# A change to a kernel

A Trainium2 kernel in raw Bass. Each change is traced through the code before it is run; then its result is given, and at the end why.

## The inputs

From the reference program:

~~~python
kernel_name = 'mk_decoder_preln_d1_seqx_r8_de60f3'
~~~

The reference program's inputs, by name, type and shape:

~~~text
x: float32 [8, 128, 256]
ctx_512: float32 [8, 128, 64]
L0_attn_Wq: float32 [256, 2048]
L0_attn_Wk: float32 [256, 2048]
L0_attn_Wv: float32 [256, 2048]
L0_attn_Wo: float32 [2048, 256]
L0_attn_betas: float32 [1, 16, 1, 128]
L0_xattn_Wq: float32 [256, 256]
L0_xattn_Wkv_expand: float32 [512, 64]
L0_xattn_Wout: float32 [256, 256]
L0_ffn_gate_kernel: float32 [256, 8]
L0_ffn_w0_kernel: float32 [8, 256, 512]
L0_ffn_w1_kernel: float32 [8, 256, 512]
L0_ffn_wo_kernel: float32 [8, 512, 256]
~~~

## The kernel

This version passes the check below. Parts that the changes do not touch are left out, as marked.

~~~python
from contextlib import ExitStack
import concourse.bass as bass
from concourse import mybir
F32 = mybir.dt.float32
F32R = mybir.dt.float32r
BF16 = mybir.dt.bfloat16
F16 = mybir.dt.float16
I32 = mybir.dt.int32
U32 = mybir.dt.uint32
ALU = mybir.AluOpType
ACT = mybir.ActivationFunctionType
AX = mybir.AxisListType
P = 128
BANK = 512
B, S, D = 8, 128, 256
KD = D // P
H, DK, SEG = 16, 128, 64
L = 64
NE = 8
HB = 4
# ... lines 21 to 30 left out
class Core:
    def __init__(self, nc, ctx):
# ... lines 33 to 55 left out
        self.tile_start = self.sb("e_tile_start", [P, TILES + 1], F32)
        self.spare_row = self.sb("e_spare_row", [P, TILES], F32)
        self.pick_no = self.sb("e_pick_no", [P, PICKS], F32)
        self.ones = self.sb("e_ones", [P, P], BF16)
        self.before = self.sb("e_before", [P, P], BF16)
# ... lines 61 to 63 left out
    def sem(self, name):
        return self.ctx.enter_context(self.nc.semaphore(name))
# ... lines 66 to 92 left out
def attention_phase(c, x, betas_t, wqk, wv, wo, ctx_t, xwq_t, xwkv_t, xwout_t, gate_w):
# ... lines 94 to 141 left out
    sem = c.sem
# ... lines 143 to 191 left out
    with nc.Block() as block:
        @block.sync
        def _(sp):
            xv = x.rearrange("b s d -> s b d")
            def load_qk(h, slot):
                sp.dma_start(qk_raw[:, slot, :], wqk[bass.ds(h, 1)].rearrange("a p n -> (a p) n")).then_inc(qk_loaded[slot], 16)
            def load_wv(g, slot):
                sp.dma_start(wv_raw[:, slot, :, :], wv[bass.ds(g, 1)].rearrange("a p (k n) -> (a p) k n", k=KD)).then_inc(wv_loaded[slot], 16)
            sp.dma_start(c.x_sb[:, 0:HB, :], xv[:, 0:HB, :]).then_inc(x_loaded[0], 16)
            sp.dma_start(c.x_sb[:, HB:B, :], xv[:, HB:B, :]).then_inc(x_loaded[1], 16)
# ... lines 202 to 205 left out
            for i in range(2):
                sp.dma_start(wo_raw[i].rearrange("p (h n) -> p h n", n=D),
                             wo[i * (H // 2):(i + 1) * (H // 2)].rearrange("h v n -> v h n")).then_inc(wo_loaded, 16)
            sp.dma_start(c.wq[:, :, :], xwq_t.rearrange("(k p) n -> p k n", p=P)).then_inc(cross_loaded, 16)
            sp.dma_start(c.wout[:, :, :], xwout_t.rearrange("(k p) n -> p k n", p=P)).then_inc(cross_loaded, 16)
            sp.dma_start(c.gate[:, :, :], gate_w.rearrange("(k p) e -> p k e", p=P)).then_inc(cross_loaded, 16)
            def step(s):
                if s.follows(2):
                    ahead = s.h + 2 if s.looped else (s.h + 2) % H
                    sp.wait_ge(qk_lo_ready, s.n + 1)
                    load_qk(ahead, s.j % 2)
                if s.member == 0 and s.follows(4):
                    sp.wait_ge(wv_lo_ready, s.pair + 1)
                    load_wv(s.next_pair(2), s.slot)
            head_steps(sp, step)
            sp.wait_ge(cross_loaded, 48)
        @block.gpsimd
        def _(pool):
# ... lines 224 to 242 left out
            def split_qk(n, slot):
                pool.wait_ge(qk_hi_ready, n + 1)
                pool.tensor_tensor(qk_lo[:, slot, :], qk_raw[:, slot, :], qk_hi[:, slot, :], ALU.subtract).then_inc(qk_lo_ready, 1)
            def split_wv(group, slot):
                pool.wait_ge(wv_hi_ready, group + 1)
                pool.tensor_tensor(wv_lo[:, slot, :, :], wv_raw[:, slot, :, :], wv_hi[:, slot, :, :],
                                   ALU.subtract).then_inc(wv_lo_ready, 1)
# ... lines 250 to 267 left out
            def router_constants(pool):
# ... lines 269 to 279 left out
                pool.tensor_scalar(c.tile_start[:, :], c.iota[:, 0:TILES + 1], float(P), None, ALU.mult).then_inc(consts, 1)
                pool.wait_ge(consts, 7)
                pool.tensor_scalar(c.spare_row[:, :], c.tile_start[:, 0:TILES], c.iota[:, P:P + 1], float(PICKS * P + 1),
                                   ALU.add, ALU.add).then_inc(consts, 1)
                pool.tensor_scalar(c.pick_no[:, :], c.tile_start[:, 0:PICKS], c.iota[:, P:P + 1], 1.0,
                                   ALU.add, ALU.add).then_inc(consts, 1)
# ... lines 286 to 291 left out
            def step(s):
                if quarter_at(s) is not None:
# ... lines 294 to 296 left out
                    pool.tensor_tensor(lo, raw, hi, ALU.subtract).then_inc(wo_lo_ready, 1)
# ... lines 298 to 422 left out
        def _(dve):
# ... lines 424 to 433 left out
            def normalise(half):
                some = slice(half * HB, (half + 1) * HB)
                dve.wait_ge(std_ready, half + 1)
                dve.reciprocal(c.rstd[:, some], c.std[:, some]).then_inc(ln_chain, 1)
                dve.wait_ge(ln_chain, 2 * half + 2)
                for b in range(half * HB, (half + 1) * HB):
                    dve.tensor_scalar(c.xn[:, b, :], c.x_sb[:, b, :], c.meanvar[:, b, 0:1], c.rstd[:, b:b + 1],
                                      ALU.subtract, ALU.mult).then_inc(xn_ready, 1)
            def transposed_x(half):
                for k in range(KD):
                    dve.wait_ge(xt_hi_ready, half * KD + k + 1)
                    hi, lo = (in_offsets(t[:, k, half * TOK:(half + 1) * TOK]) for t in (xt_hi, xt_lo))
                    dve.tensor_tensor(lo, in_rows(c.bank[4 + k]), hi, ALU.subtract).then_inc(xt_lo_ready, 1)
            def sigma_of(n):
                dve.wait_ge(expneg_ready, n + 1)
                dve.scalar_tensor_tensor(out=sigma[:, :, :, 0:SEG], in0=linear_in, scalar=1.0, in1=exp_neg[:, :, :, :],
                                         op0=ALU.add, op1=ALU.max).then_inc(sigma_ready, 1)
# ... lines 451 to 456 left out
            dve.tensor_scalar(gate_exp[:, :, :], gate_exp[:, :, :], 1.0, None, ALU.add).then_inc(gate_made, 1)
            dve.wait_ge(gate_made, 1)
            dve.reciprocal(gate[:, :, :], gate_exp[:, :, :]).then_inc(gate_made, 1)
            sigma_of(0)
            transposed_x(1)
            def step(s):
# ... lines 463 to 468 left out
                dve.tensor_tensor(shifted[:, :, :, :], soft_ps, row_max[:, :, :].unsqueeze(3).to_broadcast([P, HP, 2, SEG]),
                                  ALU.subtract).then_inc(shifted_ready, 1)
                dve.wait_ge(lin_done, s.n + 1)
                dve.tensor_reduce(sums[:, HB:HB + HP], lin_ps, AX.X, ALU.add)
                dve.wait_ge(probs_ready, s.n + 1)
                dve.tensor_reduce(sums[:, 0:HB], probs[:, :, :, :].rearrange("p j g t -> p (j g) t"), AX.X,
                                  ALU.add).then_inc(sums_ready, 1)
                dve.wait_ge(sums_ready, s.n + 1)
                dve.reciprocal(inv[:, :], sums[:, :]).then_inc(inv_ready, 1)
# ... lines 478 to 480 left out
                dve.tensor_tensor(weights[:, :, 1:3, :], probs[:, :, :, :],
                                  inv[:, 0:HB].rearrange("p (j g) -> p j g", j=HP).unsqueeze(3).to_broadcast([P, HP, 2, SEG]),
                                  ALU.mult)
                dve.tensor_tensor(weights[:, :, 0, :], lin_ps[:, :, 0:SEG],
                                  inv[:, HB:HB + HP].unsqueeze(2).to_broadcast([P, HP, SEG]), ALU.mult).then_inc(weights_ready, 1)
# ... lines 486 to 503 left out
            def split_qk(n, slot):
                dve.wait_ge(qk_hi_ready, n + 1)
                dve.tensor_tensor(qk_lo[:, slot, :], qk_raw[:, slot, :], qk_hi[:, slot, :], ALU.subtract).then_inc(qk_lo_ready, 1)
            def split_wv(group, slot):
                dve.wait_ge(wv_hi_ready, group + 1)
                dve.tensor_tensor(wv_lo[:, slot, :, :], wv_raw[:, slot, :, :], wv_hi[:, slot, :, :],
                                  ALU.subtract).then_inc(wv_lo_ready, 1)
            def add_memory(h, n):
                dve.wait_ge(att_ready, n * 2 + 2)
                out = att_of(h, 1)
                dve.scalar_tensor_tensor(out=out, in0=near_ps[:, :, 0, :], scalar=gate[:, 0, bass.ds(h, 1)],
                                         in1=out, op0=ALU.mult, op1=ALU.add).then_inc(memory_added, 1)
            def split_att(b):
# ... lines 517 to 524 left out
                dve.tensor_tensor(by_offset(att_lo, b), att_by_offset(b), by_offset(att_hi, b), ALU.subtract).then_inc(att_lo_ready, 1)
            def add_output(b):
                dve.wait_ge(out_done, b + 1)
                rows = c.x_sb[:, b, :]
                dve.tensor_tensor(rows, rows, o_ps[b % 2], ALU.add).then_inc(x_added, 1)
            def normalise_for_cross(batches, n):
# ... lines 531 to 540 left out
                dve.reciprocal(c.rstd[:, some], c.std[:, some]).then_inc(ln2_chain, 1)
                dve.wait_ge(ln2_chain, 2 * n + 2)
                for b in batches:
                    dve.tensor_scalar(c.xn[:, b, :], c.x_sb[:, b, :], c.meanvar[:, b, 0:1], c.rstd[:, b:b + 1],
                                      ALU.subtract, ALU.mult)
# ... lines 546 to 556 left out
        def _(pe):
# ... lines 558 to 565 left out
            def keep_busy(times):
                filled = sigma[:, :, :, :].rearrange("p a b t -> p (a b t)")
                for _ in range(times):
                    pe.matmul(c.bank[2][:, :], filled[:, 0:P], filled[:, 0:BANK], start=True, stop=True)
# ... lines 570 to 646 left out
            keep_busy(4)
            pe.wait_ge(consts_ready, 6)
            transpose_x(0)
            keep_busy(2)
# ... lines 651 to 657 left out
            def step(s):
# ... lines 659 to 686 left out
                cols = slice(s.member * DK, (s.member + 1) * DK)
                for b in range(HB):
                    far = pe.matmul(far_ps[:, b, :], v_sb[SEG:P, s.slot, b, cols], weights_t[SEG:P, b // 2, late_place(b), :],
# ... lines 690 to 692 left out
                    near = pe.matmul(near_ps[:, b, :, :], v_sb[0:SEG, s.slot, b, cols], weights_t[0:SEG, b // 2, both, :],
                                     start=True, stop=True)
                far.then_inc(far_done, 1)
                near.then_inc(near_done, 1)
                if not s.at(HALVES - 1, H - 1):
                    linear_scores(s.n + 1)
                if s.at(0, H - 1):
                    project(s.n + 2, 1, s.member, True)
                elif s.at(HALVES - 1, H - 1):
                    cross_products(range(6, 8))
                if s.at(s.half, H - 1):
                    output(s.half)
            head_steps(pe, step)
    phase.close()
NX, HD = 16, 16
M = 512
KM = M // P
# ... lines 710 to 715 stand in the diff
def cross_phase(c):
    nc = c.nc
    phase = ExitStack()
    def sb(name, shape, dt):
        return c.sb(name, shape, dt, phase)
    wq, wout, k_t, v_sb, mask, parity, consts = c.wq, c.wout, c.k_t, c.v, c.x_mask, c.parity, c.x_consts
    xn_t = sb("x_xn_t", [P, KD, B * S], F32)
    q_low = sb("x_q_low", [P, 2, B * S], F32)
    v_pad = sb("x_v_pad", [P, 2, NX, ROWG], F32)
    neg_max = sb("x_neg_max", [P, 2, CH], F32)
    probs = sb("x_probs", [P, 2, CH, S], F32)
    probs_t = sb("x_probs_t", [P, 2, CH, S], F32)
    sums = sb("x_sums", [P, 2, KD, 4, 2], F32)
    inv_sums = sb("x_inv_sums", [P, NX], F32)
    inv = sb("x_inv", [P, D], F32)
# ... lines 731 to 733 left out
    q_sel = [q_low, c.xn[:, :, :].rearrange("p b d -> p (b d)").rearrange("p (o t) -> p o t", o=2)]
    s_ps = [c.psum[:, 2 * i * BANK:2 * (i + 1) * BANK].rearrange("p (h t) -> p h t", h=CH) for i in range(2)]
    t_ps = c.psum[:, 4 * BANK:6 * BANK].rearrange("p (h t) -> p h t", h=CH)
    ht_ps = c.bank[6][:, 0:KD * S].rearrange("p (k s) -> p k s", k=KD)
    xt_ps = [c.bank[i][:, :].rearrange("p (k t) -> p k t", k=KD) for i in range(B // 2)]
    logit_ps = [c.bank[4 + (i > 1) + (i > 2)][:, 0:B * NE].rearrange("p (b e) -> p b e", b=B) for i in range(B // 2)]
    it_ps = c.bank[7][:, 0:KD * S].rearrange("p (k s) -> p k s", k=KD)
    y_ps = c.bank[7][:, KD * S:KD * S + D]
    sem = c.sem
    v_zeroed, stats_made = sem("x_v_zeroed"), sem("x_stats_made")
    xt_done, xt_low_ready, xt_high_ready = sem("x_xt_done"), sem("x_xt_low_ready"), sem("x_xt_high_ready")
    q_done, q_low_ready, q_rest_ready, padded = sem("x_q_done"), sem("x_q_low_ready"), sem("x_q_rest_ready"), sem("x_padded")
    s_done, neg_ready = sem("x_s_done"), sem("x_neg_ready")
    probs_ready, t_done, t_ready = sem("x_probs_ready"), sem("x_t_done"), sem("x_t_ready")
    var3_ready, std3_ready, ln3_chain, xn3_ready = sem("e_var_ready"), sem("e_std_ready"), sem("e_ln_chain"), sem("e_xn_ready")
    top_chain = sem("e_top_chain")
    xt3_done, xt3_ready, logits_done = sem("e_xt_done"), sem("e_xt_ready"), sem("e_logits_done")
    w_loaded = [sem(f"e_w_loaded{i}") for i in range(2)]
    w_hi_ready, w_split = sem("e_w_hi_ready"), sem("e_w_split")
    inv_spread, t_first_ready = sem("x_inv_spread"), sem("x_t_first_ready")
    pv_done, inv_ready, heads_ready = sem("x_pv_done"), sem("x_inv_ready"), sem("x_heads_ready")
    it_done, it_ready, y_done, y_added = sem("x_it_done"), sem("x_it_ready"), sem("x_y_done"), sem("x_y_added")
    def chunk_heads(ch):
        return [(r * 4 + k * 2 + odd, 2 * ch + r, k, odd) for r in range(2) for k in range(KD) for odd in range(2)]
    def across_groups(ch):
        heads = chunk_heads(ch)
        return [head for pair in zip(heads[:CH // 2], heads[CH // 2:]) for head in pair]
# ... lines 761 to 766 stand in the diff
        return slice(2 * pair * S, 2 * (pair + 1) * S)
# ... lines 768 to 778 stand in the diff
            pool.wait_ge(v_zeroed, 1)
            def pad_values(b):
                values = v_sb[:, b, :].rearrange("p (g o d) -> p g o d", o=2, d=HD)
                out = v_pad[:, b % 2, :, :].rearrange("p (g o) n -> p g (o n)", o=2)
                if b >= 2:
                    pool.wait_ge(pv_done, b - 1)
                for odd in range(2):
                    first = odd * (ROWG + HD)
                    last = pool.tensor_copy(out[:, :, first:first + HD], values[:, :, odd, :])
                last.then_inc(padded, 1)
            pad_values(0)
            pad_values(1)
# ... lines 791 to 801 stand in the diff
                act.wait_ge(xt_done, half * KD + 1)
                act.activation(xn_t[:, 0, half * BANK:(half + 1) * BANK], c.bank[half * KD][:, :], ACT.Copy).then_inc(xt_low_ready, 1)
            act.wait_ge(consts, c.n_x_consts)
            for pair in range(2):
                act.wait_ge(q_done, pair + 1)
                for odd in range(2):
                    last = act.activation(q_sel[0][:, odd, pair_tokens(pair)], q_banks(pair)[0], ACT.Copy,
                                          scale=parity[:, odd:odd + 1])
                last.then_inc(q_low_ready, 1)
            def step(b):
                for ch in range(2):
                    u = 2 * b + ch
                    act.wait_ge(neg_ready, u + 1)
                    if u >= 2:
                        act.wait_ge(t_done, u - 1)
                    if b >= 2:
                        act.wait_ge(inv_ready, b - 1)
                    for place, group, k, odd in chunk_heads(ch):
                        if place == CH // 2 and u >= 1:
                            copy_weights(u - 1, 1 - ch)
                            if ch == 0:
                                spread_inverse(b - 1)
                        last = act.activation(probs[:, ch, place, :], s_ps[ch][:, place, :], ACT.Exp,
                                              bias=neg_max[:, ch, place:place + 1], accum_out=sums[:, b % 2, k, group, odd:odd + 1])
                    last.then_inc(probs_ready, 1)
            def spread_inverse(b):
                act.wait_ge(inv_ready, b + 1)
                wait_past(act, it_done, b)
                act.activation(inv[:, :].rearrange("p (h d) -> p h d", h=NX),
# ... lines 831 to 837 stand in the diff
            copy_weights(2 * B - 1, 1)
            spread_inverse(B - 1)
            def std_of(some, n):
                act.wait_ge(var3_ready, n)
# ... lines 842 to 848 stand in the diff
        @block.vector
        def _(dve):
            for half in range(HALVES):
                dve.wait_ge(xt_done, half * KD + 2)
                dve.tensor_copy(xn_t[:, 1, half * BANK:(half + 1) * BANK], c.bank[half * KD + 1][:, :]).then_inc(xt_high_ready, 1)
            dve.wait_ge(consts, c.n_x_consts)
            def select(pair, blocks):
                dve.wait_ge(q_done, pair + 1)
                for k in blocks:
                    for odd in range(2):
                        last = dve.tensor_scalar(q_sel[k][:, odd, pair_tokens(pair)], q_banks(pair)[k],
                                                 parity[:, odd:odd + 1], None, ALU.mult)
                last.then_inc(q_rest_ready, 1)
            select(0, (1,))
# ... lines 863 to 868 left out
            def step(b):
                maximum(2 * b)
                if b == 0:
                    select(2, range(KD))
                if b >= 1:
                    invert_sums(b - 1)
                    copy_weights(2 * b - 1, 1)
                if b >= 2:
                    add_output(b - 2)
                maximum(2 * b + 1)
                if b == 0:
                    select(3, range(KD))
                if b >= 1:
                    normalise(b - 1)
# ... lines 883 to 889 stand in the diff
                dve.wait_ge(probs_ready, 2 * b + 2)
                wait_past(dve, inv_spread, b)
                dve.reciprocal(inv_sums[:, :], sums[:, b % 2, :, :, :].rearrange("p k g o -> p (k g o)")).then_inc(inv_ready, 1)
            def normalise(b):
                dve.wait_ge(it_done, b + 1)
                dve.tensor_copy(inv_t[:, :, :], it_ps).then_inc(it_ready, 1)
                dve.wait_ge(it_ready, b + 1)
                dve.wait_ge(pv_done, b + 1)
                wait_past(dve, y_done, b)
                dve.tensor_tensor(heads_t[:, :, :], ht_ps, inv_t[:, :, :], ALU.mult).then_inc(heads_ready, 1)
            def add_output(b):
                dve.wait_ge(y_done, b + 1)
                rows = c.x_sb[:, b, :]
                dve.tensor_tensor(rows, rows, y_ps, ALU.add).then_inc(y_added, 1)
                dve.wait_ge(y_added, b + 1)
                dve.bn_stats(c.stats[:, b, :], rows).then_inc(stats_made, 1)
            batches(dve, step)
            invert_sums(B - 1)
            copy_weights(2 * B - 1, 1)
            add_output(B - 2)
            dve.wait_ge(stats_made, B - 1)
            for b in range(B - 1):
                last = dve.bn_aggr(c.meanvar[:, b, :], c.stats[:, b, :])
            last.then_inc(var3_ready, 1)
            normalise(B - 1)
            def layernorm(b):
                dve.tensor_scalar(c.xn[:, b, :], c.x_sb[:, b, :], c.meanvar[:, b, 0:1], c.rstd[:, b:b + 1],
                                  ALU.subtract, ALU.mult).then_inc(xn3_ready, 1)
# ... lines 918 to 932 stand in the diff
                dve.wait_ge(logits_done, some.stop // 2)
                dve.tensor_copy(c.logits[:, some, :], logit_ps[some.stop // 2 - 1][:, some, :]).then_inc(top_chain, 1)
                dve.wait_ge(top_chain, 2 * first + 1)
                for b in range(some.start, some.stop):
                    last = dve.max(c.top[:, b, :], c.logits[:, b, :])
                last.then_inc(top_chain, 1)
                dve.wait_ge(top_chain, 2 * first + 2)
                for b in range(some.start, some.stop):
                    dve.max_index(c.top_idx[:, b, :], c.top[:, b, :], c.logits[:, b, :])
            rank_experts(0, slice(0, 4))
            rank_experts(1, slice(4, 6))
            rank_experts(2, slice(6, 8))
        @block.tensor
        def _(pe):
# ... lines 947 to 951 left out
            def project_queries(pair):
# ... lines 953 to 957 left out
                for i in range(KD):
                    for k in range(KD):
                        last = pe.matmul(q_banks(pair)[i], wq[:, k, i * P:(i + 1) * P], xn_t[:, k, pair_tokens(pair)],
                                         start=k == 0, stop=k == KD - 1)
                last.then_inc(q_done, 1)
# ... lines 963 to 978 left out
            def weigh(b):
# ... lines 980 to 985 left out
                for k in range(KD):
                    for odd in range(2):
                        for group in range(4):
                            last = pe.matmul(ht_ps[group * ROWG:(group + 1) * ROWG, k, :], v_pad[:, b % 2, k * CH + group * 2 + odd, :],
                                             probs_t[:, group // 2, (group % 2) * 4 + k * 2 + odd, :], start=odd == 0, stop=odd == 1)
# ... lines 991 to 1030 left out
            def keep_busy(times, bank):
                for _ in range(times):
                    pe.matmul(c.bank[bank][:, 0:D], c.ident[:, :], c.wout[:, 0, :], start=True, stop=True)
            weigh(B - 1)
            transpose_inverse(B - 1)
            keep_busy(3, 0)
            project(B - 1)
            keep_busy(4, 3)
            def transpose_xn(i):
                pe.wait_ge(xn3_ready, 2 * i + 2)
                for b in range(2):
                    for k in range(KD):
                        last = pe.transpose(xt_ps[i][:, k, b * S:(b + 1) * S], c.xn[:, 2 * i + b, k * P:(k + 1) * P], c.ident[:, :])
                last.then_inc(xt3_done, 1)
            def choose(i):
                pe.wait_ge(xt3_ready, i + 1)
                for b in range(2 * i, 2 * i + 2):
                    for k in range(KD):
                        last = pe.matmul(logit_ps[i][:, b, :], xn3_t[:, k, b * S:(b + 1) * S], c.gate[:, k, :],
                                         start=k == 0, stop=k == KD - 1)
                last.then_inc(logits_done, 1)
            for i in range(B // 2):
# ... lines 1053 to 1058 stand in the diff
PICKS = TOPK * B
TILES = (TOPK * B * S + NE * (P - 1)) // P
EW, OW = NE_WIDTH, KM * D
TO_TILES = float(3 * P * 2 ** 22)
def expert_phase(c, xn_dram, picks_dram, out):
    nc = c.nc
    phase = ExitStack()
    def sb(name, shape, dt):
        return c.sb(name, shape, dt, phase)
    xn = c.xn
    iota, tile_start, spare_row, ones, before, consts = c.iota, c.tile_start, c.spare_row, c.ones, c.before, c.e_consts
    ones_f = sb("e_ones_f", [P, NE], F32)
    top, top_idx, pick_no = c.top, c.top_idx, c.pick_no
    chosen_id = sb("e_chosen_id", [P, B, TOPK], F32)
    chosen = sb("e_chosen", [P, TOPK, B, NE], F32)
    either = sb("e_either", [P, B + 1, NE], BF16)
    diff = sb("e_diff", [P, B], F32)
    ratio = sb("e_ratio", [P, B], F32)
    share = sb("e_share", [P, TOPK, B], F32)
# ... lines 1078 to 1084 left out
    reached = c.v[:, :, :].rearrange("p b d -> p (b d)")[:, 0:PICKS * TILES].rearrange("p (n t) -> p n t", n=PICKS)
    in_tile = sb("e_in_tile", [P, PICKS, TILES], F16)
    tile_of = sb("e_tile_of", [P, PICKS], F32)
    at_row = sb("e_at_row", [P, PICKS], F32)
    row_hot = sb("e_row_hot", [P, PICKS, P], F16)
    pick = sb("e_pick", [P, TILES], F32)
    spare = sb("e_spare", [P, TILES], F32)
    token_row = sb("e_token_row", [P, TILES], U32)
    pick_row = sb("e_pick_row", [P, TILES], U32)
    ended = sb("e_ended", [1, TILES, NE], F32)
    owner_f = sb("e_owner_f", [1, TILES], F32)
    owner = sb("e_owner", [1, 2, TILES], I32)
    x_rows, y_rows = c.wq, c.wout
    x_hi = sb("e_x_hi", [P, 2, KD, P], F32R)
    x_lo = sb("e_x_lo", [P, 2, KD, P], F32R)
    wo_raw = c.k_t
    wo_hi = sb("e_wo_hi", [P, 2, OW], F32R)
    wo_lo = sb("e_wo_lo", [P, 2, OW], F32R)
    silu, inner = (xn[:, i * HB:(i + 1) * HB, :].rearrange("p b d -> p (b d)").rearrange("p (a m) -> p a m", a=2) for i in range(2))
    inner_hi = sb("e_inner_hi", [P, 2, KM, P], F32R)
    inner_lo = sb("e_inner_lo", [P, 2, KM, P], F32R)
    picked = [c.v, c.k_t[:, :, :].rearrange("p k n -> p (k n)").rearrange("p (b d) -> p b d", b=B)]
    x_ps = c.bank[0][:, 0:KD * P].rearrange("p (k t) -> p k t", k=KD)
    t_ps = c.bank[1].rearrange("p (m t) -> p m t", m=KM)
    y_ps = [c.bank[2][:, 0:D], c.bank[3][:, 0:D]]
    h_ps = [(c.bank[4], c.bank[5]), (c.bank[6], c.bank[7])]
# ... lines 1111 to 1116 stand in the diff
    tokens_known, picks_known, owner_known = sem("e_tokens_known"), sem("e_picks_known"), sem("e_owner_known")
    x_loaded = [sem(f"e_x_loaded{i}") for i in range(2)]
    y_stored = [sem(f"e_y_stored{i}") for i in range(2)]
    x_done, x_ready, x_lo_ready = sem("e_x_done"), sem("e_x_ready"), sem("e_x_lo_ready")
    wo_loaded = [sem(f"e_wo_loaded{i}") for i in range(2)]
    wo_hi_ready, wo_lo_ready = sem("e_wo_hi_ready"), sem("e_wo_lo_ready")
    h_done, silu_ready, inner_ready = sem("e_h_done"), sem("e_silu_ready"), sem("e_inner_ready")
    t_done, t_ready, t_lo_ready, y_done, y_ready = sem("e_t_done"), sem("e_t_ready"), sem("e_t_lo_ready"), sem("e_y_done"), sem("e_y_ready")
    gathered = [sem(f"e_gathered{i}") for i in range(B)]
    mixed, out_stored = sem("e_mixed"), sem("e_out_stored")
    def tiles(eng, step):
        for slot in range(2):
            step(slot, slot, 0, TILES - 1 - slot)
        with eng.Fori(1, (TILES - 3) // 2) as pair:
            for slot in range(2):
                step(pair * 2 + slot, slot, pair, None)
        for tile in range(TILES - 3, TILES):
            step(tile, tile % 2, tile // 2, TILES - 1 - tile)
    def more(left, n):
        return left is None or left >= n
    picks = picks_dram[1:1 + PICKS * P, :].rearrange("(k b p) d -> k p b d", k=TOPK, b=B)
    with nc.Block() as block:
        @block.sync
        def _(sp):
            sp.dma_start(xn_dram[0:1, :], xn[0:1, 0, :]).then_inc(xn_stored, 16)
            for k in range(TOPK):
                sp.dma_start(xn_dram[1 + k * B * P:1 + (k + 1) * B * P, :].rearrange("(b p) d -> p b d", p=P), xn[:, :, :]).then_inc(xn_stored, 16)
            sp.wait_ge(owner_known, 1)
            def load_wo(tile, slot):
                owned_by = sp.value_load(owner[0:1, 1, bass.ds(tile, 1)], min_val=0, max_val=NE - 1)
                sp.dma_start(wo_raw[:, slot, :], c.expert_wo[bass.ds(owned_by, 1)].rearrange("e p n -> (e p) n")).then_inc(wo_loaded[slot], 16)
            def step(tile, slot, pair, left):
                if more(left, 2):
                    sp.wait_ge(wo_lo_ready, tile + 1)
                    load_wo(tile + 2, slot)
            sp.wait_ge(x_loaded[0], 16)
            load_wo(0, 0)
            load_wo(1, 1)
            tiles(sp, step)
            for slot in range(2):
                sp.wait_ge(y_stored[slot], 16 * ((TILES + 1 - slot) // 2))
            for b in range(B):
                sp.dma_start(picked[0][:, b, :], picks[0, :, b, :]).then_inc(gathered[b], 16)
            for b in range(0, B, 2):
                sp.wait_ge(mixed, TOPK * b + 3)
                sp.dma_start(out[b], c.x_sb[:, b, :]).then_inc(out_stored, 16)
# ... lines 1163 to 1168 stand in the diff
                slot = tile % 2
                pool.indirect_dma_start(out=x_rows[:, slot, :], out_offset=None, in_=xn_dram,
                                        in_offset=bass.IndirectOffsetOnAxis(ap=token_row[:, tile:tile + 1], axis=0)
                                        ).then_inc(x_loaded[slot], 16)
            def store(tile):
                slot = tile % 2
                pool.wait_ge(y_ready, tile + 1)
                pool.indirect_dma_start(out=picks_dram, out_offset=bass.IndirectOffsetOnAxis(ap=pick_row[:, tile:tile + 1], axis=0),
                                        in_=y_rows[:, slot, :], in_offset=None).then_inc(y_stored[slot], 16)
            load(0)
            load(1)
            pool.wait_ge(picks_known, 1)
            for tile in range(TILES):
                if tile + 2 < TILES:
                    pool.wait_ge(x_done, tile + 1)
# ... lines 1184 to 1186 left out
            store(TILES - 1)
        @block.scalar
        def _(act):
            act.wait_ge(diff_ready, 1)
            act.activation(ratio[:, :], diff[:, :], ACT.Exp).then_inc(ratio_ready, 1)
            def columns(tile, slot):
                act.wait_ge(x_done, tile + 1)
                act.activation(x_hi[:, slot, :, :], x_ps, ACT.Copy).then_inc(x_ready, 1)
# ... lines 1195 to 1216 left out
            for slot in range(2):
                act.wait_ge(y_stored[slot], 16 * ((TILES + 1 - slot) // 2))
# ... lines 1219 to 1222 left out
                act.dma_start(out[b], c.x_sb[:, b, :]).then_inc(out_stored, 16)
        @block.vector
        def _(dve):
            n_route = [0]
            def chained(instruction):
                n_route[0] += 1
                instruction.then_inc(route, 1)
                dve.wait_ge(route, n_route[0])
            dve.wait_ge(consts, 9)
            dve.memset(ones_f[:, :], 1.0)
            dve.memset(either[:, B, :], 0.0)
            dve.tensor_tensor(diff[:, :], top[:, :, 1], top[:, :, 0], ALU.subtract).then_inc(diff_ready, 1)
            chained(dve.tensor_copy(chosen_id[:, :, :], top_idx[:, :, 0:TOPK]))
            ids = iota[:, 0:NE].unsqueeze(1).to_broadcast([P, B, NE])
            for k in range(TOPK):
# ... lines 1238 to 1247 stand in the diff
            chained(dve.tensor_reduce(n_tiles[:, :], n_over[:, :, :], AX.X, ALU.add))
            chained(dve.tensor_tensor_scan(end_tile[:, :], ones_f[:, :], n_tiles[:, :], 0.0, ALU.mult, ALU.add))
            chained(dve.tensor_tensor(base[:, :], end_tile[:, :], n_tiles[:, :], ALU.subtract))
            chained(dve.scalar_tensor_tensor(out=place[:, :, :], in0=base[:, :].unsqueeze(1).to_broadcast([P, B, NE]), scalar=float(P),
                                             in1=rank_ps[:, 0:B, :], op0=ALU.mult, op1=ALU.add))
            for k in range(TOPK):
                last = dve.tensor_tensor(place_k[:, k, :, :], chosen[:, k, :, :], place[:, :, :], ALU.mult)
            chained(last)
            chained(dve.tensor_reduce(row_f[:, :, :], place_k[:, :, :, :], AX.X, ALU.add))
            rows = row_f[:, :, :].rearrange("p k b -> p (k b)")
# ... lines 1258 to 1266 stand in the diff
                                  at_row[:, some].unsqueeze(2).to_broadcast([P, B, P]), ALU.is_equal).then_inc(hot_ready, 1)
            dve.wait_ge(inverted, 1)
            dve.tensor_copy(token_row[:, :], invert_ps).then_inc(tokens_known, 1)
            chained(dve.tensor_tensor(ended[:, :, :], end_tile[0:1, :].unsqueeze(1).to_broadcast([1, TILES, NE]),
                                      iota[0:1, 0:TILES].unsqueeze(2).to_broadcast([1, TILES, NE]), ALU.is_le))
            chained(dve.tensor_reduce(owner_f[:, :], ended[:, :, :], AX.X, ALU.add))
            chained(dve.tensor_scalar(owner_f[:, :], owner_f[:, :], float(NE - 1), None, ALU.min))
# ... lines 1274 to 1279 stand in the diff
            chained(dve.tensor_tensor(spare[:, :], spare[:, :], pick[:, :], ALU.add))
            dve.tensor_copy(pick_row[:, :], spare[:, :]).then_inc(picks_known, 1)
            def gated(tile, slot):
                dve.wait_ge(h_done, tile * 2 + 2)
                dve.wait_ge(silu_ready, tile + 1)
                dve.tensor_tensor(inner[:, slot, :], h_ps[slot][1], silu[:, slot, :], ALU.mult).then_inc(inner_ready, 1)
            def x_rest(tile, slot):
                dve.wait_ge(x_ready, tile + 1)
                dve.tensor_tensor(x_lo[:, slot, :, :], x_ps, x_hi[:, slot, :, :], ALU.subtract).then_inc(x_lo_ready, 1)
            def wo_rest(tile, slot):
                dve.wait_ge(wo_hi_ready, tile + 1)
                dve.tensor_tensor(wo_lo[:, slot, :], wo_raw[:, slot, :], wo_hi[:, slot, :], ALU.subtract).then_inc(wo_lo_ready, 1)
            dve.wait_ge(xn_stored, 48)
            x_rest(0, 0)
# ... lines 1294 to 1296 left out
            def step(tile, slot, pair, left):
                dve.wait_ge(t_ready, tile + 1)
                dve.tensor_tensor(inner_lo[:, slot, :, :], t_ps, inner_hi[:, slot, :, :], ALU.subtract).then_inc(t_lo_ready, 1)
# ... lines 1300 to 1309 left out
            for b in range(0, B, 2):
                for k in range(TOPK):
                    for i in range(2):
                        if k == 0:
                            dve.wait_ge(gathered[b + i], 16 * TOPK)
                        else:
                            dve.wait_ge(mixed, TOPK * b + i + 1)
                        dve.scalar_tensor_tensor(out=c.x_sb[:, b + i, :], in0=picked[k][:, b + i, :], scalar=share[:, k, b + i:b + i + 1],
                                                 in1=c.x_sb[:, b + i, :], op0=ALU.mult, op1=ALU.add).then_inc(mixed, 1)
        @block.tensor
        def _(pe):
            pe.wait_ge(consts, 9)
            pe.wait_ge(either_ready, 1)
            pe.matmul(rank_ps, before[:, :], either[:, :, :], start=True, stop=False, skip_group_check=True)
            for b in range(B):
# ... lines 1325 to 1330 stand in the diff
                last = pe.matmul(invert_ps, row_hot[:, n, :], in_tile[:, n, :], start=n == 0, stop=n == PICKS - 1)
            last.then_inc(inverted, 1)
            for _ in range(7):
                pe.matmul(c.bank[7][:, 0:D], c.ident[:, :], c.x_sb[:, 0, :], start=True, stop=True)
            def expert_of(tile):
                return pe.value_load(owner[0:1, 0, bass.ds(tile, 1)], min_val=0, max_val=(NE - 1) * EW)
            def columns(tile, slot, pair, first):
                pe.wait_ge(x_loaded[slot], pair * 16 + 16)
                if not first:
                    pe.wait_ge(x_lo_ready, tile)
                for k in range(KD):
                    last = pe.transpose(x_ps[:, k, :], x_rows[:, slot, k * P:(k + 1) * P], c.ident[:, :])
# ... lines 1343 to 1353 stand in the diff
                pe.wait_ge(inner_ready, tile + 1)
                wait_past(pe, t_lo_ready, tile)
                for m in range(KM):
                    last = pe.transpose(t_ps[:, m, :], inner[:, slot, m * P:(m + 1) * P], c.ident[:, :])
                last.then_inc(t_done, 1)
            def reduce(tile, slot, pair):
                pe.wait_ge(t_ready, tile + 1)
                pe.wait_ge(wo_lo_ready, tile + 1)
                wait_past(pe, y_ready, pair * 2)
                for m in range(KM):
                    for wo in (wo_hi, wo_lo):
                        pe.matmul(y_ps[slot], inner_hi[:, slot, m, :], wo[:, slot, m * D:(m + 1) * D],
                                  start=m == 0 and wo is wo_hi, stop=False)
                pe.wait_ge(t_lo_ready, tile + 1)
# ... lines 1368 to 1390 left out
def decoder_layer(nc, x, betas_t, wqk, wv, wo, ctx_t, xwq_t, xwkv_t, xwout_t, gate_w, expert_w, expert_wo, out):
    xn_dram = nc.dram_tensor("xn_dram", (1 + PICKS * P, D), F32, kind="Internal").ap()
    picks_dram = nc.dram_tensor("picks_dram", (1 + (PICKS + TILES) * P, D), F32, kind="Internal").ap()
    with ExitStack() as ctx:
        c = Core(nc, ctx)
        attention_phase(c, x, betas_t, wqk, wv, wo, ctx_t, xwq_t, xwkv_t, xwout_t, gate_w)
        c.expert_w_hi = c.sb("expert_w_hi", [P, NE * EW], F32R)
        c.expert_w_lo = c.sb("expert_w_lo", [P, NE * EW], F32R)
        c.expert_w, c.expert_wo = expert_w, expert_wo
        cross_phase(c)
        expert_phase(c, xn_dram, picks_dram, out)
def kernel(x, ctx_512, L0_attn_Wq, L0_attn_Wk, L0_attn_Wv, L0_attn_Wo, L0_attn_betas, L0_xattn_Wq, L0_xattn_Wkv_expand,
# ... lines 1403 to 1416 left out
    arrays = {
# ... lines 1418 to 1427 left out
        "expert_w": laid(np.concatenate([rows(L0_ffn_w0_kernel), rows(L0_ffn_w1_kernel)], axis=-1)),
# ... lines 1429 to 1436 left out
~~~

## The check

Each version is built for the chip and then run in the instruction-level simulator with its race detector on. The run must end, and the outputs must be finite and agree with the reference within bounds. A version can fail by a data race, a semaphore race, a deadlock, NaN or inf, wrong values, a read of memory that it has not written, or a refusal by the build. The simulator fills memory that was never written with NaN and refuses most reads of bytes that still belong to an earlier tile.

## Change 1, to the kernel above

~~~diff
--- before.py
+++ after.py
@@ -710,6 +710,7 @@
 NE_WIDTH = 2 * KD * M
 PIECE = NE_WIDTH // 2
 PIECES = 2 * NE
+EARLY = 3
 CROSS_SCALE = 1.0 / float(HD) ** 0.5
 CH = NX // 2
 ROWG = 32
@@ -761,6 +762,10 @@
     def batches(eng, step):
         for b in range(B):
             step(b)
+    def raw_piece(n):
+        if n < EARLY:
+            return probs_t[:, n % 2, :, :].rearrange("p h t -> p (h t)")
+        return xn_t[:, n % 2, :]
     def q_banks(pair):
         return [c.bank[4 + 2 * (pair % 2) + k][:, 0:2 * S] for k in range(KD)]
     def pair_tokens(pair):
@@ -768,11 +773,12 @@
     with nc.Block() as block:
         @block.sync
         def _(sp):
-            sp.wait_ge(q_done, B // 2)
             for n in range(PIECES):
-                if n >= 2:
+                if n == EARLY:
+                    sp.wait_ge(q_done, B // 2)
+                if 2 <= n < EARLY or n >= EARLY + 2:
                     sp.wait_ge(w_split, n - 1)
-                sp.dma_start(xn_t[:, n % 2, :], c.expert_w[n // 2][:, (n % 2) * PIECE:(n % 2 + 1) * PIECE]).then_inc(w_loaded[n % 2], 16)
+                sp.dma_start(raw_piece(n), c.expert_w[n // 2][:, (n % 2) * PIECE:(n % 2 + 1) * PIECE]).then_inc(w_loaded[n % 2], 16)
         @block.gpsimd
         def _(pool):
             pool.memset(v_pad[:, :, :, :], 0.0).then_inc(v_zeroed, 1)
@@ -791,11 +797,11 @@
             for n in range(PIECES):
                 cols = slice(n * PIECE, (n + 1) * PIECE)
                 pool.wait_ge(w_loaded[n % 2], 16 * (n // 2 + 1))
-                pool.tensor_copy(c.expert_w_hi[:, cols], xn_t[:, n % 2, :]).then_inc(w_hi_ready, 1)
+                pool.tensor_copy(c.expert_w_hi[:, cols], raw_piece(n)).then_inc(w_hi_ready, 1)
                 pool.wait_ge(w_hi_ready, n + 1)
-                pool.tensor_tensor(c.expert_w_lo[:, cols], xn_t[:, n % 2, :], c.expert_w_hi[:, cols], ALU.subtract).then_inc(w_split, 1)
-                if n >= 2 and n % 2 == 0 and n // 2 + 1 < B:
-                    pad_values(n // 2 + 1)
+                pool.tensor_tensor(c.expert_w_lo[:, cols], raw_piece(n), c.expert_w_hi[:, cols], ALU.subtract).then_inc(w_split, 1)
+                if n >= EARLY + 1 and n % 2 == 0 and n // 2 < B:
+                    pad_values(n // 2)
         @block.scalar
         def _(act):
             for half in range(HALVES):
@@ -831,7 +837,9 @@
                                inv_sums[:, :].unsqueeze(2).to_broadcast([P, NX, HD]), ACT.Copy).then_inc(inv_spread, 1)
             def copy_weights(u, ch):
                 act.wait_ge(t_done, u + 1)
-                if u >= 2:
+                if u < 2:
+                    act.wait_ge(w_split, EARLY)
+                else:
                     act.wait_ge(pv_done, u // 2)
                 act.activation(probs_t[:, ch, CH // 2:CH, :], t_ps[:, CH // 2:CH, :], ACT.Copy).then_inc(t_ready, 1)
             batches(act, step)
@@ -842,7 +850,7 @@
                 act.activation(c.std[:, some], c.meanvar[:, some, 1], ACT.Sqrt, bias=c.eps[:, :]).then_inc(std3_ready, 1)
             std_of(slice(0, B - 1), 1)
             for i in range(B // 2):
-                if i == 1:
+                if i == 0:
                     std_of(slice(B - 1, B), 2)
                 act.wait_ge(xt3_done, i + 1)
                 act.activation(xn3_t[:, :, 2 * i * S:2 * (i + 1) * S], xt_ps[i], ACT.Copy).then_inc(xt3_ready, 1)
@@ -883,7 +891,9 @@
                 copy_weights(2 * b, 0)
             def copy_weights(u, ch):
                 dve.wait_ge(t_done, u + 1)
-                if u >= 2:
+                if u < 2:
+                    dve.wait_ge(w_split, EARLY)
+                else:
                     dve.wait_ge(pv_done, u // 2)
                 dve.tensor_copy(probs_t[:, ch, 0:CH // 2, :], t_ps[:, 0:CH // 2, :]).then_inc(t_first_ready, 1)
             def invert_sums(b):
@@ -918,15 +928,16 @@
             dve.wait_ge(std3_ready, 1)
             dve.reciprocal(c.rstd[:, 0:B - 1], c.std[:, 0:B - 1]).then_inc(ln3_chain, 1)
             dve.wait_ge(ln3_chain, 1)
-            for b in range(HB):
+            for b in range(2):
                 layernorm(b)
             add_output(B - 1)
             dve.wait_ge(stats_made, B)
             dve.bn_aggr(c.meanvar[:, B - 1, :], c.stats[:, B - 1, :]).then_inc(var3_ready, 1)
-            for b in range(HB, B - 1):
+            for b in range(2, 6):
                 layernorm(b)
             dve.wait_ge(std3_ready, 2)
             dve.reciprocal(c.rstd[:, B - 1:B], c.std[:, B - 1:B]).then_inc(ln3_chain, 1)
+            layernorm(6)
             dve.wait_ge(ln3_chain, 2)
             layernorm(B - 1)
             def rank_experts(first, some):
@@ -1053,6 +1064,8 @@
                 transpose_xn(i)
                 if i > 0:
                     choose(i - 1)
+                if i in (1, 2):
+                    keep_busy(2, 3)
             choose(B // 2 - 1)
     phase.close()
 TOPK = 2
@@ -1111,6 +1124,7 @@
     rank_ps = c.bank[1][:, 0:(B + 1) * NE].rearrange("p (b e) -> p b e", b=B + 1)
     invert_ps = c.bank[2][:, 0:TILES]
     sem = c.sem
+    reached_ready, in_tile_ready = sem("e_reached_ready"), sem("e_in_tile_ready")
     route, diff_ready, ratio_ready = sem("e_route"), sem("e_diff_ready"), sem("e_ratio_ready")
     either_ready, counts_done = sem("e_either_ready"), sem("e_counts_done")
     xn_stored, hot_ready, inverted = sem("e_xn_stored"), sem("e_hot_ready"), sem("e_inverted")
@@ -1163,6 +1177,9 @@
             sp.wait_ge(out_stored, 16 * B)
         @block.gpsimd
         def _(pool):
+            pool.wait_ge(reached_ready, 1)
+            pool.tensor_tensor(in_tile[:, :, :], reached[:, :, :], pick_no[:, :].unsqueeze(2).to_broadcast([P, PICKS, TILES]),
+                               ALU.mult).then_inc(in_tile_ready, 1)
             pool.wait_ge(xn_stored, 48)
             pool.wait_ge(tokens_known, 1)
             def load(tile):
@@ -1238,10 +1255,6 @@
                 last = dve.tensor_tensor(chosen[:, k, :, :], ids, chosen_id[:, :, k].unsqueeze(2).to_broadcast([P, B, NE]), ALU.is_equal)
             chained(last)
             dve.tensor_tensor(either[:, 0:B, :], chosen[:, 0, :, :], chosen[:, 1, :, :], ALU.add).then_inc(either_ready, 1)
-            dve.wait_ge(ratio_ready, 1)
-            chained(dve.tensor_scalar(share[:, 1, :], ratio[:, :], 1.0, None, ALU.add))
-            chained(dve.reciprocal(share[:, 0, :], share[:, 1, :]))
-            chained(dve.tensor_tensor(share[:, 1, :], share[:, 0, :], ratio[:, :], ALU.mult))
             dve.wait_ge(counts_done, 1)
             chained(dve.tensor_tensor(n_over[:, :, :], rank_ps[:, B, :].unsqueeze(2).to_broadcast([P, NE, NE]),
                                       tile_start[:, 0:NE].unsqueeze(1).to_broadcast([P, NE, NE]), ALU.is_gt))
@@ -1258,9 +1271,8 @@
             chained(dve.tensor_scalar(tile_of[:, :], rows, 0.5 - P / 2, TO_TILES, ALU.add, ALU.add))
             chained(dve.tensor_scalar(tile_of[:, :], tile_of[:, :], -TO_TILES, None, ALU.add))
             chained(dve.tensor_tensor(at_row[:, :], rows, tile_of[:, :], ALU.subtract))
-            chained(dve.tensor_tensor(reached[:, :, :], tile_of[:, :].unsqueeze(2).to_broadcast([P, PICKS, TILES]),
-                                      tile_start[:, 0:TILES].unsqueeze(1).to_broadcast([P, PICKS, TILES]), ALU.is_equal))
-            dve.tensor_tensor(in_tile[:, :, :], reached[:, :, :], pick_no[:, :].unsqueeze(2).to_broadcast([P, PICKS, TILES]), ALU.mult)
+            dve.tensor_tensor(reached[:, :, :], tile_of[:, :].unsqueeze(2).to_broadcast([P, PICKS, TILES]),
+                              tile_start[:, 0:TILES].unsqueeze(1).to_broadcast([P, PICKS, TILES]), ALU.is_equal).then_inc(reached_ready, 1)
             for k in range(TOPK):
                 some = slice(k * B, (k + 1) * B)
                 dve.tensor_tensor(row_hot[:, some, :], iota[:, 0:P].unsqueeze(1).to_broadcast([P, B, P]),
@@ -1274,6 +1286,10 @@
             dve.tensor_copy(owner[:, 1, :], owner_f[:, :])
             chained(dve.tensor_scalar(owner_f[:, :], owner_f[:, :], float(EW), None, ALU.mult))
             dve.tensor_copy(owner[:, 0, :], owner_f[:, :]).then_inc(owner_known, 1)
+            dve.wait_ge(ratio_ready, 1)
+            chained(dve.tensor_scalar(share[:, 1, :], ratio[:, :], 1.0, None, ALU.add))
+            chained(dve.reciprocal(share[:, 0, :], share[:, 1, :]))
+            chained(dve.tensor_tensor(share[:, 1, :], share[:, 0, :], ratio[:, :], ALU.mult))
             chained(dve.tensor_copy(pick[:, :], invert_ps))
             chained(dve.tensor_scalar(spare[:, :], pick[:, :], 0.0, None, ALU.is_equal))
             chained(dve.tensor_tensor(spare[:, :], spare[:, :], spare_row[:, :], ALU.mult))
@@ -1325,6 +1341,7 @@
                 last = pe.matmul(rank_ps[:, b + 1:B + 1, :], ones[:, :], either[:, b:b + 1, :].to_broadcast([P, B - b, NE]),
                                  start=False, stop=b == B - 1, skip_group_check=True)
             last.then_inc(counts_done, 1)
+            pe.wait_ge(in_tile_ready, 1)
             for n in range(PICKS):
                 if n % B == 0:
                     pe.wait_ge(hot_ready, n // B + 1)
@@ -1343,11 +1360,13 @@
                 last.then_inc(x_done, 1)
             def expand(tile, slot, i, at):
                 if i == 0:
-                    pe.wait_ge(x_lo_ready, tile + 1)
+                    pe.wait_ge(x_ready, tile + 1)
                 for k in range(KD):
                     cols = bass.ds(at + (i * KD + k) * M, M)
                     pe.matmul(h_ps[slot][i], x_hi[:, slot, k, :], c.expert_w_hi[:, cols], start=k == 0, stop=False)
                     pe.matmul(h_ps[slot][i], x_hi[:, slot, k, :], c.expert_w_lo[:, cols], start=False, stop=False)
+                    if i == 0 and k == 0:
+                        pe.wait_ge(x_lo_ready, tile + 1)
                     last = pe.matmul(h_ps[slot][i], x_lo[:, slot, k, :], c.expert_w_hi[:, cols], start=False, stop=k == KD - 1)
                 last.then_inc(h_done, 1)
             def transpose_inner(tile, slot):
~~~

### Trace

Step 1. Hunks in order.
- `EARLY = 3` is added.
- `raw_piece(n)` returns a `probs_t` half for n < 3, otherwise an `xn_t` half.
- The sync loop has new waits. `q_done` is waited for only at n == 3, and `w_split` only for n == 2 and n >= 5.
- The pool split loop reads `raw_piece(n)`, and `pad_values(n // 2)` runs for even n from 4.
- Scalar and vector `copy_weights` wait for `w_split` >= 3 when u < 2.
- `std_of` for batch 7 moves to i == 0, and the layernorm order changes around it.
- `keep_busy(2, 3)` is added on bank 3 for i in 1, 2.
- Expert phase: two new semaphores, `in_tile` moves to pool, the share instructions move later, PE waits for `in_tile_ready`, and `expand` starts on `x_ready`.

Step 2. Shapes. `NE_WIDTH` = 2·2·512 = 2048, so `PIECE` = 1024. A `probs_t` half is CH·S = 8·128 = 1024 floats, and an `xn_t` half is B·S = 1024. Sources match destinations, and no SBUF tensor is added.

Step 3. Data slots by hand. Piece 0 goes to probs_t[0], 1 to probs_t[1], 2 to probs_t[0], 3 to xn_t[1], 4 to xn_t[0], 5 to xn_t[1]. Piece 2 overwrites piece 0 after `w_split` >= 1. Piece 5 overwrites piece 3 after `w_split` >= 4. Piece 15 waits for 14, which covers piece 13. Pieces 3 and 4 need only the queries finished with `xn_t`, and `sp.wait_ge(q_done, B // 2)` at n == 3 gives that. The byte reuse is sound.

Step 4. Are the loaded semaphores as well guarded as the bytes? The increment is `.then_inc(w_loaded[n % 2], 16)`, and the wait is `pool.wait_ge(w_loaded[n % 2], 16 * (n // 2 + 1))`.
- Piece 1 adds 16 to w_loaded[1], and pool waits for 16.
- Piece 3 adds 16 to the same semaphore. Before issuing it, sync has waited for `w_split` >= 1 (at n == 2) and `q_done` >= 4. `w_split` 1 says that piece 0 is split and says nothing of piece 1. The old code waited for `w_split` >= 2 here, which implied that pool had passed piece 1's wait.
- Piece 4 adds 16 to w_loaded[0] with no wait of its own. Piece 2 is issued on that semaphore just before, and pool waits for 32 for it. With piece 0's 16 present, the other 16 may come partly from piece 2 and partly from piece 4. The old code waited for `w_split` >= 3.
- Piece 5 waits for `w_split` 4, so piece 3 is consumed; from there on the pattern is guarded again.

Step 5. Could another chain order them? `q_done` is incremented by PE after the query matmuls, which read `wq` and `xn_t`. For `q_done` to imply piece 1 or 2 loaded, PE would have to depend on `w_split`. The only new consumers of `w_split` are the `copy_weights` calls. On vector, `select(3, ...)`, which waits for `q_done` 4, precedes `copy_weights(0, 0)` at the end of step 0. So `q_done` 4 comes before vector's first wait for `w_split` 3. On scalar, the first copy comes inside the u = 1 exps, and nothing shown makes the fourth projection wait for that copy. Part of the PE order is left out. Nothing printed carries piece 1 or piece 2's completion to sync before pieces 3 and 4.

Step 6. Does sharing the sync queue help? The Trainium skill's DMA page states that completion is not FIFO per issuing engine. It adds that two DMAs in flight on one semaphore can satisfy a wait before the earlier has landed, each SDMA engine posting its own +1. Pool's wait for 32 can therefore be met by piece 4's increments, and for 16 by piece 3's. This is a wait that different increments can meet. In ordinary timing the query phase is probably long enough for pieces 1 and 2 to land first, so values would likely be right; the ordering itself is absent.

Step 7. Deadlock around `w_split` 3? Pool does pads 0 and 1, then pieces 0 to 2 need only their loads. `w_split` reaches 3 without any `pv_done`. At n = 4 `pad_values(2)` waits for `pv_done` 1, which needs the first copies, now released. Trips n = 4..14 give pads 2..7, all six wanted. No cycle.

Step 8. Do the probabilities collide with raw pieces? The first writes of `probs_t` are by u = 0 and u = 1 copies, both after `w_split` 3, when all pool reads of probs_t[0] and [1] are complete. For u >= 2 the program order on each engine carries this. Closed.

Step 9. Layernorm. `xn3_ready` rises for b = 0, 1, then 2..5, then 6, 7; PE asks for 2, 4, 6, 8. Scalar at i == 0 waits for `var3_ready` 2, raised after `add_output(7)`, which needs `project(B - 1)`; PE issues that before `transpose_xn(0)`. Batch 7 waits for `ln3_chain` 2. No cycle and no missing batch.

Step 10. The new `keep_busy(2, 3)` writes bank 3 at i = 1, 2. `xt_ps[3]` is bank 3 but is written only at i = 3 on the same queue; scalar then reads banks 1 and 2, and logits use 4, 4, 5, 6. No conflict.

Step 11. `in_tile` on pool has SBUF operands only: `reached`, `pick_no`, `in_tile`. Vector raises `reached_ready` on the writing instruction, and PE waits for `in_tile_ready` before reading. `c.v` is overwritten only much later by the `picked[0]` loads. `pick_no` comes from the earlier block. Legal and ordered.

Step 12. The share instructions keep `ratio_ready` and their chaining. `n_route` counts calls, so dropping two links stays consistent. They still precede the final mix.

Step 13. `expand` reads `x_hi` after `x_ready` tile+1; the first `x_lo` read is at k = 0, right after the new `x_lo_ready` wait. Later k and i = 1 follow it. The weights are complete from the cross block. Vector reading bank 0 beside PE writing banks 4 to 7 touches different banks.

Step 14. Forecast: the one open fault is Step 4's, where loads 1 and 3 share w_loaded[1] and loads 2 and 4 share w_loaded[0] without the earlier wait having passed. A detector that follows ordering should report a semaphore race at pool's `w_loaded` waits, early in the cross phase. If it went by actual times alone, the version could pass.

Verdict before the run: it fails with a semaphore race (chance of passing: 14 in 100).

### Result

The version failed with a semaphore race.

~~~text
SemaphoreRace: SP (I-3333) increments semaphore 186:e_w_loaded1 from 16 to 32 and is not ordered after Pool (I-3370)'s wait for it >= 16, which can be met by SP (I-3329) (incremented it to 16) and also by this update: on hardware the wait may pass after either.
~~~

## Trying a fix

Step 4 found this: SP's I-3329 is piece 1, I-3333 is piece 3 raising `e_w_loaded1` from 16 to 32, and Pool's I-3370 is piece 1's wait for 16. Piece 4 repeats the slip against piece 2's wait. Both need `w_split` >= n - 1 before issue.

~~~diff
--- before.py
+++ after.py
@@ -777,5 +777,5 @@
                 if n == EARLY:
                     sp.wait_ge(q_done, B // 2)
-                if 2 <= n < EARLY or n >= EARLY + 2:
+                if n >= 2:
                     sp.wait_ge(w_split, n - 1)
                 sp.dma_start(raw_piece(n), c.expert_w[n // 2][:, (n % 2) * PIECE:(n % 2 + 1) * PIECE]).then_inc(w_loaded[n % 2], 16)
~~~

Piece 3 now follows `w_split` 2 and piece 4 follows `w_split` 3, so Pool has passed its wait for the previous load on each semaphore. Those counts need only pieces 0 to 2, so no cycle arises, and the early loads into `probs_t` stay. The semaphore and byte counts are unchanged. The remaining risk is a fault hidden behind this one, chiefly in the later expert reordering, where parts are not printed. Chance of passing: 87 in 100.

The patched version passed the check.

The run confirms that piece 3's increment is now ordered after Pool's wait for piece 1, and shows no second fault; the patched version was not run on a chip. The message names only pieces 1 and 3; the same slip between pieces 2 and 4 is read from the code. The patch cures the fault with more order than needed: load 3 can no longer be in flight while piece 1 is being split, nor load 4 while piece 2 is. "Both need `w_split` >= n - 1" is too strong. It would also do for SP to wait at n == 3 and n == 4 for `w_loaded[n % 2]` >= `16 * (n // 2)`, the earlier load's own count, or to give the pieces from `EARLY` on separate semaphores, with Pool's counts set to match.

## Why change 1 failed

The rule is in the message and in the Trainium skill's DMA page: two DMAs in flight on one semaphore can satisfy a wait before the earlier has landed. Before the change, `if n >= 2` made SP wait for `w_split` >= n - 1, so Pool had passed the wait for the previous load on that semaphore. The new condition skips that wait at n == 3 and n == 4, and `q_done` does not order piece 3's increment after Pool's wait for piece 1 or after piece 1's own increments. A chip could split a partly landed piece into wrong weights, if the loads overlap (not run).

The trace in hindsight. The forecast was right. Step 4 decided it, and step 6 added the skill page's rule on shared DMA semaphores. One number is false: step 12 says "dropping two links", but only one chained call goes, the one around `reached`. `in_tile` was never chained and the three share calls only move. Its conclusion stands because `n_route` counts calls. Step 5 rested partly on left-out PE lines; the message settles that no order reached piece 1's wait. Step 14's doubt about a detector going by actual times is settled by "is not ordered after". The patched version keeps the changes of steps 7 to 13 and passes, which supports closing them, though no run tested those hunks alone.

To carry over. When a change removes a buffer-reuse wait because the new loads go to other bytes, check the completion semaphore separately. If it is shared with an earlier load, and the wait for the earlier load does not count the later one too, the later load's increments must be ordered after that wait, or after the increments which that wait counts.
